# A change to a kernel

A Trainium2 kernel in Tile. Each change is traced through the code before it is run; then its result is given, and at the end why.

## The inputs

The reference program's inputs, by name, type and shape:

~~~text
x: float32 [64, 128, 256]
ctx_1024: float32 [64, 128, 256]
L0_xattn_igate_w: float32 [8, 768]
L0_xattn_igate_b: float32 [8]
L0_xattn_fgate_w: float32 [8, 768]
L0_xattn_fgate_b: float32 [8]
L0_xattn_ln_scale: float32 [256]
L0_ffn_w1: float32 [1024, 256]
L0_ffn_conv_w: float32 [1024, 1, 3]
L0_ffn_conv_b: float32 [1024]
L0_ffn_w2: float32 [256, 1024]
~~~

## The kernel

This version passes the check below. Parts that the changes do not touch are left out, as marked.

~~~python
from contextlib import ExitStack
import concourse.bass as bass
import concourse.tile as tile
from concourse import mybir
from concourse.masks import make_identity
from concourse._compat import with_exitstack
F32 = mybir.dt.float32
BF16 = mybir.dt.bfloat16
F16 = mybir.dt.float16
AF = mybir.ActivationFunctionType
ALU = mybir.AluOpType
AX = mybir.AxisListType
P = 128
D = 256
NH = 8
DH = D // NH
FF = 1024
NC = FF // P
G = 4
N = G * P
J = 2
E4 = 4
MM, MA = 25 * J - 1, 24 * J
M = MM + MA + 3
EPS = 1e-6
LN_EPS = 1e-5
QK_SCALE = 1.0 / DH**0.5
Q = 32
CLIP = 1e-5
TINY = 2.0**-24
MAGIC = 12582912.0
MASK = -1e30
LOWEST = -3.0e38
EXP_LN = "natural_log_exp_and_others"
PE, DVE, ACT, EXP, SILU, POOL, SP = "PE", "DVE", "ACT", "EXP", "SILU", "POOL", "SP"
HOP = 0.2
TABLE = 1.3
LAND = 3.0
RANK = {
# ... lines 40 to 43 left out
class Event:
    def __init__(self):
        self.time, self.waiting = None, []
class Slots:
    def __init__(self, n):
        self.free, self.waiting = n, []
class Thread:
    def __init__(self, rank, gen, time):
        self.rank, self.gen, self.time, self.engine, self.ask = rank, gen, time, None, None
class Issue:
    def __init__(self, to_exp):
        self.free = dict.fromkeys((PE, DVE, ACT, POOL, SP), 0.0)
        self.pending = []
        self.now = 0.0
        self.table, self.burst, self.to_exp = None, False, to_exp
    def spawn(self, rank, gen):
        self.advance(Thread((rank, len(self.pending)), gen, self.now))
    def set(self, event, after=0.0):
        event.time = self.now + after
        waiting, event.waiting = event.waiting, []
        for th in waiting:
            self.wake(th, event.time)
    def give(self, slots, n=1, after=0.0):
        slots.free += n
        slots.waiting.sort(key=lambda w: w[0].rank)
        while slots.waiting and slots.waiting[0][1] <= slots.free:
            th, want = slots.waiting.pop(0)
            slots.free -= want
            self.wake(th, self.now + after)
    def wake(self, th, time):
        if time > th.time:
            th.time, th.engine = time, None
        self.advance(th)
    def advance(self, th):
        outer = self.now
        while True:
# ... lines 80 to 83 left out
            if isinstance(ask, Event):
                if ask.time is None:
                    ask.waiting.append(th)
                    break
                if ask.time > th.time:
                    th.time, th.engine = ask.time, None
            elif isinstance(ask[0], Slots):
                slots, n = ask
                if slots.waiting or slots.free < n:
                    slots.waiting.append((th, n))
                    break
                slots.free -= n
# ... lines 96 to 99 left out
        self.now = outer
    def run(self):
        while self.pending:
            best = None
            for th in self.pending:
                kind = th.ask[0]
                if kind == EXP and self.burst:
                    continue
                engine = ACT if kind in (EXP, SILU) else kind
                start = max(self.free[engine], th.time + (HOP if th.engine != engine else 0.0))
                key = (start, th.rank)
                if best is None or key < best[0]:
                    best = key, th, engine
            (start, _), th, engine = best
            self.pending.remove(th)
            kind, us = th.ask
            if kind in (EXP, SILU) and self.table != kind:
                us += TABLE
                self.table = kind
                if kind == EXP:
                    self.to_exp()
            self.free[engine] = th.time = start + us
            th.engine = engine
            self.advance(th)
# ... lines 124 to 139 left out
):
    nc = tc.nc
    B = x.shape[0]
    NG = B // G
    NB = NG // J
    const = ctx.enter_context(tc.tile_pool(name="const", bufs=1))
    io = ctx.enter_context(tc.tile_pool(name="io", bufs=5))
    work = ctx.enter_context(tc.tile_pool(name="work", bufs=2))
    big = ctx.enter_context(tc.tile_pool(name="big", bufs=1))
    small = ctx.enter_context(tc.tile_pool(name="small", bufs=3))
    dram = ctx.enter_context(tc.tile_pool(name="dram", bufs=1, space=bass.MemoryType.DRAM))
    ps = ctx.enter_context(tc.tile_pool(name="ps", bufs=8, space=bass.MemoryType.PSUM))
    ctx.enter_context(tc.manual_schedule())
    iss = Issue(lambda: nc.scalar.preload_act_table_set(EXP_LN))
    spawn, set_, give = iss.spawn, iss.set, iss.give
    free = {
        "x": 6, "c": 2, "va": 4, "kT": 3, "qT": 3, "xn": 1, "batch": 1, "parts": 1,
# ... lines 157 to 159 left out
    slots = {k: Slots(n) for k, n in free.items()}
    bufs = lambda tag: dict(tag=tag, bufs=free[tag])
    take = lambda tag, n=1: (slots[tag], n)
    drop = lambda tag, n=1, after=0.0: give(slots[tag], n, after)
    E = lambda n: [Event() for _ in range(n)]
    rank = lambda kind, g: g + RANK[kind]
    loaded_x, loaded_c, loaded_v = E(NG), E(NG), E(NG)
    xs, cs, vs = {}, {}, {}
    def load_x(g):
        yield take("x")
        yield SP, 0.55
        xs[g] = io.tile([P, G, D], F32, name=f"x_{g}", **bufs("x"))
        nc.sync.dma_start(xs[g], x[g * G : (g + 1) * G].rearrange("b s d -> s b d"))
        set_(loaded_x[g], LAND)
    def load_c(g):
        yield take("c")
        yield SP, 0.55
        cs[g] = io.tile([P, G, D], F32, name=f"c_{g}", **bufs("c"))
        nc.sync.dma_start(cs[g], cx[g * G : (g + 1) * G].rearrange("b s d -> s b d"))
        set_(loaded_c[g], LAND)
    def load_v(g):
        yield take("va")
        yield POOL, 0.2
        vs[g] = va = io.tile([P, G, NH, DH + 1], F32, name=f"va_{g}", **bufs("va"))
        nc.gpsimd.memset(va[:, :, :, DH : DH + 1], 1.0)
        for b in range(G):
            yield SP, 0.55
            nc.sync.dma_start(
                va[:, b, :, 0:DH], cx[g * G + b].rearrange("s (h d) -> s h d", d=DH)
            )
        set_(loaded_v[g], 2 * LAND)
    ident = const.tile([P, P], F32, name="ident")
    identb = const.tile([P, P], BF16, name="identb")
    identh = const.tile([P, P], F16, name="identh")
    ones = const.tile([P, P], F32, name="ones")
    mhalf = const.tile([P, G], F32, name="mhalf")
    one_col = const.tile([P, 1], F32, name="one_col")
    lnsb = const.tile([P, D], F32, name="lnsb")
    gb = const.tile([P, 2], F32, name="gb")
    cw = const.tile([P, NC, 3], F32, name="cw")
    cb = const.tile([P, NC], F32, name="cb")
    maskb = const.tile([P, 4, Q], BF16, name="maskb")
    have_ident, have_mask, have_images = E(3)
    def basics():
        yield POOL, 1.5
        make_identity(nc, ident)
        yield DVE, 1.5
        nc.vector.memset(mhalf, -0.5)
        nc.vector.memset(one_col, 1.0)
        nc.vector.memset(ones, 1.0)
        nc.vector.tensor_copy(identb, ident)
        nc.vector.tensor_copy(identh, ident)
        set_(have_ident)
    def small_loads():
        yield SP, 1.7
        nc.sync.dma_start(cw, conv_w.rearrange("(c p) o k -> p c (o k)", p=P))
        with nc.allow_non_contiguous_dma(reason="1024 biases, once"):
            nc.sync.dma_start(cb, conv_b.rearrange("(c p) -> p c", p=P))
        nc.sync.dma_start(lnsb, ln_scale.partition_broadcast(P))
    def masks():
        yield POOL, 1.5
        maskf = const.tile([P, 4, Q], F32, name="maskf")
        nc.gpsimd.memset(maskf, 0.0)
        for j in range(P // Q):
            nc.gpsimd.affine_select(
                out=maskf[Q * j : Q * j + Q], in_=maskf[Q * j : Q * j + Q], compare_op=ALU.is_ge,
                fill=MASK, base=0, pattern=[[0, 4], [1, Q]], channel_multiplier=-1,
            )
        yield DVE, 0.2
        nc.vector.tensor_copy(maskb, maskf)
        set_(have_mask)
    right_at = [dram.tile([G, 25 * E4, NH, P], BF16, name=f"right_at_{i}") for i in range(2)]
    left_at = [dram.tile([P, 3, P], BF16, name=f"left_at_{i}") for i in range(2)]
    lefts = [const.tile([M, G, J, P], BF16, name=f"left_{i}") for i in range(2)]
    all_rights = [
        const.tile([M, NH, P], BF16, name=f"right_{i}") for i in range(free["right"])
    ]
    def right_blocks(n):
        rows = right_at[n % 2].rearrange("q r h s -> (q r h s)").rearrange("(p w) -> p w", p=P)
        return rows[:, : 3 * NH * P].rearrange("p (i c) -> p i c", i=3)[:, :, :P]
    def images():
        yield POOL, 4.0
        own_a = const.tile([M, NH, J, 3], F32, name="own_a")
# ... lines 243 to 247 left out
        own_m = const.tile([M, J], F32, name="own_m")
# ... lines 249 to 257 left out
        block = const.tile([M, P // Q], F32, name="block")
# ... lines 259 to 263 left out
        behind = const.tile([M, P // Q], F32, name="behind")
# ... lines 265 to 274 left out
        heads = const.tile([M, NH], F32, name="heads")
# ... lines 276 to 286 left out
        for i, right in enumerate(all_rights):
# ... lines 288 to 304 left out
    gwt = const.tile([P, 4, 2, J, E4 * NH], F32, name="gwt")
    have_gwt = Event()
    def gate_weights():
        yield take("yq")
        yield SP, 1.1
        gw = big.tile([NH, 2, 3 * D], F32, name="gw", **bufs("yq"))
        nc.sync.dma_start(gw[:, 0, :], igate_w)
        nc.sync.dma_start(gw[:, 1, :], fgate_w)
        gb8 = const.tile([NH, 2], F32, name="gb8")
# ... lines 314 to 321 left out
        own8 = const.tile([NH, P // NH, NH], F32, name="own8")
        nc.vector.tensor_copy(own8, ident[:NH, :NH].unsqueeze(1).to_broadcast([NH, P // NH, NH]))
        yield take("ps", 2)
        yield PE, 2.0
        gwp = ps.tile([P, 2, 4, NH], F32, tag="ps", name="gwp")
        gbp = ps.tile([P, 2], F32, tag="ps", name="gbp")
# ... lines 328 to 349 left out
    wabs = const.tile([P, 2], F32, name="wabs")
    wmean = const.tile([P, 2], F32, name="wmean")
    wscale = const.tile([P, 2], F32, name="wscale")
    undo = const.tile([P, 2], F32, name="undo")
    w1T = const.tile([P, D // P, FF], F16, name="w1T")
    w2T = const.tile([P, NC, D], F16, name="w2T")
    have_scales, have_w1, have_w2 = E(3)
    def weights():
        yield take("dm", 2)
        yield ACT, 1.1
        w1f = big.tile([P, NC, D], F32, name="w1f", **bufs("dm"))
        nc.scalar.dma_start(w1f, w1.rearrange("(c p) d -> p c d", p=P))
        w2f = big.tile([P, 2, FF], F32, name="w2f", **bufs("dm"))
        nc.scalar.dma_start(w2f, w2.rearrange("(c p) f -> p c f", p=P))
        landed = Event()
        set_(landed, 4 * LAND)
        yield landed
        yield DVE, 5.0
        for j, wf in enumerate((w1f, w2f)):
            nc.vector.tensor_reduce(
                wabs[:, j : j + 1], wf, AX.XY, ALU.add, apply_absolute_value=True
            )
        yield take("ps")
        yield PE, 0.5
        wps = ps.tile([P, 2], F32, tag="ps", name="wps")
        nc.tensor.matmul(wps, lhsT=ones, rhs=wabs, start=True, stop=True)
        yield DVE, 0.5
        nc.vector.tensor_scalar(wmean, wps, 1.0 / (D * FF), CLIP, ALU.mult, ALU.max)
        nc.vector.reciprocal(wscale, wmean)
        nc.vector.tensor_scalar_mul(undo, wmean, 1.0 / (127.0 * TINY))
        drop("ps")
        set_(have_scales)
        for j, (wf, wT, have) in enumerate(((w1f, w1T, have_w1), (w2f, w2T, have_w2))):
            rows, cols = wf.shape[1], wf.shape[2]
            yield take("u")
            wq = big.tile([P, rows, cols], F16, name=f"wq_{j}", **bufs("u"))
            yield DVE, 1.2
            nc.vector.tensor_scalar(wf, wf, wscale[:, j : j + 1], MAGIC, ALU.mult, ALU.add)
            yield DVE, 1.2
            nc.vector.tensor_scalar(wf, wf, MAGIC, 1.0, ALU.subtract, ALU.min)
            yield DVE, 1.2
            nc.vector.tensor_scalar_max(wq, wf, -1.0)
            drop("dm")
            for k in range(cols // P):
                for c0 in range(0, rows, 4):
                    n = min(4, rows - c0)
                    yield take("ps")
                    yield PE, 0.1 * n
                    tp = ps.tile([P, 4 * P], F16, tag="ps", name=f"wtp_{j}_{k}_{c0}")
                    for c in range(n):
                        nc.tensor.transpose(
                            tp[:, c * P : (c + 1) * P],
                            wq[:, c0 + c, k * P : (k + 1) * P], identh,
                        )
                    yield ACT, 0.5
                    nc.scalar.copy(wT[:, k, c0 * P : (c0 + n) * P], tp[:, : n * P])
                    drop("ps")
            drop("u")
            set_(have)
    def stats(mv, src, name):
        n = src.shape[1]
        st = small.tile([P, n, 6], F32, tag=f"st{n}", name=f"st_{name}")
        for b in range(n):
            nc.vector.bn_stats(st[:, b], src[:, b])
        for b in range(n):
            nc.vector.bn_aggr(mv[:, b], st[:, b])
# ... lines 416 to 418 left out
    def turn(g, src, dst, k, done, count, tag):
        yield take("ps")
        yield PE, 0.95
        tp = ps.tile([P, N], F32, tag="ps", name=f"tp_{dst.name}_{k}")
        for b in range(G):
            nc.tensor.transpose(
                tp[:, b * P : (b + 1) * P], src[:, b, k * P : (k + 1) * P], ident
            )
        count[g] += 1
        if count[g] == 2:
            drop(tag)
        yield ACT, 0.55
        nc.scalar.copy(dst[:, k, :], tp)
        drop("ps")
        set_(done[k])
    def keys(g):
        yield loaded_c[g]
        yield have_ident
        yield take("kT")
        kTs[g] = work.tile([P, 2, N], F32, name=f"kT_{g}", **bufs("kT"))
        for k in range(2):
            spawn(rank("keys", g), turn(g, cs[g], kTs[g], k, have_k[g], turned_c, "c"))
    def queries(g):
        yield loaded_x[g]
        yield have_ident
        mv = small.tile([P, G, 2], F32, tag="mv", name=f"mv_{g}")
        yield DVE, 2.15
        stats(mv, xs[g], f"q{g}")
        yield POOL, 1.7
        ve = small.tile([P, G], F32, tag="ve", name=f"ve_{g}")
        nc.gpsimd.tensor_scalar_add(ve, mv[:, :, 1], LN_EPS)
        rs = small.tile([P, G], F32, tag="rs", name=f"rs_{g}")
        nc.gpsimd.tensor_tensor(rs, ve, mhalf, ALU.pow)
        shift = small.tile([P, G], F32, tag="shift", name=f"shift_{g}")
# ... lines 453 to 455 left out
        xn = work.tile([P, G, D], F32, name=f"xn_{g}", **bufs("xn"))
# ... lines 457 to 463 left out
        qTs[g] = work.tile([P, 2, N], F32, name=f"qT_{g}", **bufs("qT"))
        for k in range(2):
            spawn(rank("queries", g), turn(g, xn, qTs[g], k, have_q[g], turned_q, "xn"))
    have_floor = E(NB)
    have_factor = [E(G) for _ in range(NB)]
    floors, rights = {}, {}
    def batch(n):
# ... lines 471 to 476 left out
        yield take("ps")
        gp = ps.tile([P, 2, P], F32, tag="ps", name=f"gp_{n}")
        for j in range(2):
            yield PE, 2.6
# ... lines 481 to 491 left out
        tile_ = lambda tag, shape, dt=F32: small.tile(shape, dt, tag=tag, name=f"{tag}_{n}", bufs=1)
# ... lines 493 to 498 left out
        nc.scalar.activation(e_, e_, AF.Exp, scale=-1.0)
# ... lines 500 to 547 left out
    def floor_of(n, sums):
        yield take("ps")
        yield PE, 0.3
        mp = ps.tile([P, G, E4, NH], F32, tag="ps", name=f"mp_{n}")
        nc.tensor.transpose(mp.rearrange("p q e h -> p (q e h)"), sums, ident)
        drop("batch")
        floors[n] = floor = small.tile([P, G, J, NH], F32, tag="floor", name=f"floor_{n}", bufs=3)
        yield EXP, 0.2
        nc.scalar.activation(floor, mp[:, :, :J], AF.Exp, scale=-1.0)
        drop("ps")
        yield POOL, 0.3
        nc.gpsimd.tensor_scalar_add(floor, floor, EPS)
        set_(have_floor[n])
    dms = {}
    have_dm = [[E(4) for _ in range(2)] for _ in range(NG)]
    have_c = [E(2) for _ in range(NG)]
    factor_uses = {}
    def decays(g):
        n, e = divmod(g, J)
        yield have_mask
        for pair in range(2):
            yield have_factor[n][2 * pair]
            yield take("dm")
            dms[g, pair] = big.tile([P, 2, 2, 4, P], F32, name=f"dm_{g}_{pair}", **bufs("dm"))
            spawn(rank("weigh", g), weigh(g, pair))
            for b2 in range(2):
                b = 2 * pair + b2
                yield have_factor[n][b]
                for hc in range(2):
                    yield take("ps")
                    spawn(rank("decay", g), decay(g, b, hc))
    def decay(g, b, hc):
        n, e = divmod(g, J)
        right = rights[n, b]
        yield PE, 0.7
        ap = ps.tile([P, 4, P], F32, tag="ps", name=f"ap_{g}_{b}_{hc}")
        nc.tensor.matmul(
            ap, lhsT=lefts[n % 2][:, b, e, :], rhs=right[:, 4 * hc : 4 * hc + 4, :],
            start=True, stop=False,
        )
        for j in range(P // Q):
            at = slice(Q * j, Q * j + Q)
            nc.tensor.matmul(
                ap[at, :, at], lhsT=identb[at, at], rhs=maskb[at], start=False, stop=True
            )
        factor_uses[n, b] = factor_uses.get((n, b), 0) + 1
        if factor_uses[n, b] == 2 * J:
            all_rights.append(right)
            drop("right")
            if b == G - 1:
                drop("left")
        yield EXP, 0.53
        nc.scalar.activation(dms[g, b // 2][:, b % 2, hc], ap, AF.Exp)
        drop("ps")
        set_(have_dm[g][b // 2][2 * (b % 2) + hc])
    def weigh(g, pair):
        for i in range(4):
            yield have_dm[g][pair][i]
        dm, kT, qT = dms[g, pair], kTs[g], qTs[g]
        yield take("ps", 4)
        sc = [
            ps.tile([P, 2, 2, P], F32, tag="ps", name=f"sc_{g}_{pair}_{r}") for r in range(4)
        ]
        yield PE, 2.3
        for b2 in range(2):
            tok = slice((2 * pair + b2) * P, (2 * pair + b2 + 1) * P)
            for hc in range(2):
                for r in range(4):
                    rows = slice(32 * r, 32 * r + 32)
                    nc.tensor.matmul(
                        sc[r][:, b2, hc, :], lhsT=kT[rows, hc, tok],
                        rhs=qT[rows, hc, tok], start=True, stop=True,
                    )
        if pair == 1:
            drop("kT")
            drop("qT")
        for r in range(4):
            yield DVE, 0.62
            d = dm[:, :, :, r, :]
            nc.vector.scalar_tensor_tensor(d, sc[r], QK_SCALE, d, ALU.mult, ALU.mult)
            drop("ps")
        set_(have_c[g][pair])
    hs_, mvh, nvs, dens, xcs, ams, rsx = {}, {}, {}, {}, {}, {}, {}
    have_nv = [E(G) for _ in range(NG)]
    have_h = [E(2) for _ in range(NG)]
    have_am = [E(2) for _ in range(NG)]
    values_done = [0] * NG
    def attend(g):
        yield loaded_v[g]
        for pair in range(2):
            yield have_c[g][pair]
            yield take("h")
            hs_[g, pair] = work.tile([P, 2, NH, DH], F32, name=f"h_{g}_{pair}", **bufs("h"))
            mvh[g, pair] = small.tile([P, 2, 2], F32, tag="mvh", name=f"mvh_{g}_{pair}")
            dens[g, pair] = small.tile([P, 2, NH], F32, tag="den", name=f"den_{g}_{pair}")
            yield take("ps", 2)
            for b2 in range(2):
                spawn(rank("value", g), value(g, 2 * pair + b2))
            spawn(rank("value", g), divide(g, pair))
            spawn(rank("norm", g), norm(g, pair))
    def value(g, b):
        pair, b2 = divmod(b, 2)
        dm, va = dms[g, pair], vs[g]
        yield PE, 2.6
        nvs[g, b] = nv = ps.tile([P, NH, DH + 1], F32, tag="ps", name=f"nv_{g}_{b}")
        for hd in range(NH):
            nc.tensor.matmul(
                nv[:, hd, :], lhsT=dm[:, b2, hd // 4, hd % 4, :],
                rhs=va[:, b, hd, :], start=True, stop=True,
            )
        values_done[g] += 1
        if values_done[g] % 2 == 0:
            drop("dm")
        if values_done[g] == G:
            drop("va")
        yield ACT, 0.25
        nc.scalar.activation(dens[g, pair][:, b2].unsqueeze(2), nv[:, :, DH : DH + 1], AF.Abs)
        set_(have_nv[g][b])
    def divide(g, pair):
        n, e = divmod(g, J)
        for b2 in range(2):
            yield have_nv[g][2 * pair + b2]
        yield have_floor[n]
        den, h = dens[g, pair], hs_[g, pair]
        yield DVE, 0.4
        nc.vector.scalar_tensor_tensor(
            den, den, EPS, floors[n][:, 2 * pair : 2 * pair + 2, e, :], ALU.add, ALU.max
        )
        nc.vector.reciprocal(den, den)
        for b2 in range(2):
            yield DVE, 0.42
            nc.vector.tensor_tensor(
                h[:, b2], nvs[g, 2 * pair + b2][:, :, 0:DH],
                den[:, b2].unsqueeze(2).to_broadcast([P, NH, DH]), ALU.mult,
            )
            drop("ps")
        yield DVE, 1.1
        stats(mvh[g, pair], h.rearrange("p b h d -> p b (h d)"), f"h{g}_{pair}")
        set_(have_h[g][pair])
    def norm(g, pair):
        xt = xs[g]
        yield have_h[g][pair]
        if pair == 0:
            yield take("xc")
            xcs[g] = work.tile([P, G, D], F32, name=f"xc_{g}", **bufs("xc"))
            ams[g] = small.tile([P, G], F32, tag="am", name=f"am_{g}")
            rsx[g] = small.tile([P, G], F32, tag="rsx", name=f"rsx_{g}")
        mv = mvh[g, pair]
        h = hs_[g, pair].rearrange("p b h d -> p b (h d)")
        yield POOL, 1.4
        ve = small.tile([P, 2], F32, tag="ve_h", name=f"ve_h_{g}_{pair}")
        nc.gpsimd.tensor_scalar_add(ve, mv[:, :, 1], LN_EPS)
        rs = small.tile([P, 2], F32, tag="rs_h", name=f"rs_h_{g}_{pair}")
        nc.gpsimd.tensor_tensor(rs, ve, mhalf[:, :2], ALU.pow)
        shift = small.tile([P, 2], F32, tag="shift2", name=f"shift2_{g}_{pair}")
        nc.gpsimd.tensor_tensor(shift, mv[:, :, 0], rs, ALU.mult)
        nc.gpsimd.tensor_scalar_mul(shift, shift, -1.0)
        for b2 in range(2):
            yield ACT, 0.53
            nc.scalar.activation(
                h[:, b2], h[:, b2], AF.Identity,
                bias=shift[:, b2 : b2 + 1], scale=rs[:, b2 : b2 + 1],
            )
        xp = xt[:, 2 * pair : 2 * pair + 2, :]
        yield POOL, 1.25
        nc.gpsimd.tensor_tensor(h, h, lnsb.unsqueeze(1).to_broadcast([P, 2, D]), ALU.mult)
        yield POOL, 1.25
        nc.gpsimd.tensor_tensor(xp, xp, h, ALU.add)
        drop("h")
        mv = small.tile([P, 2, 2], F32, tag="mvx", name=f"mvx_{g}_{pair}")
        yield DVE, 1.1
        stats(mv, xp, f"x{g}_{pair}")
        xc = xcs[g]
        for b2 in range(2):
            b = 2 * pair + b2
            yield ACT, 0.45
            nc.scalar.activation(
                xc[:, b, :], xt[:, b, :], AF.Identity, bias=mv[:, b2, 0:1], scale=-1.0
            )
        yield DVE, 0.62
        nc.vector.tensor_reduce(
            ams[g][:, 2 * pair : 2 * pair + 2], xc[:, 2 * pair : 2 * pair + 2, :], AX.X, ALU.max,
            apply_absolute_value=True,
        )
        yield POOL, 0.9
        ve = small.tile([P, 2], F32, tag="ve_x", name=f"ve_x_{g}_{pair}")
        nc.gpsimd.tensor_scalar_add(ve, mv[:, :, 1], LN_EPS)
        nc.gpsimd.tensor_tensor(rsx[g][:, 2 * pair : 2 * pair + 2], ve, mhalf[:, :2], ALU.pow)
        set_(have_am[g][pair])
    have_xqT, have_row = E(NG), E(NG)
    xqTs, rows1 = {}, {}
    def quantize_x(g):
        for pair in range(2):
# ... lines 741 to 746 left out
        fx = small.tile([P, G], F32, tag="fx", name=f"fx_{g}")
# ... lines 748 to 751 left out
        sx = small.tile([P, G], F32, tag="sx", name=f"sx_{g}")
# ... lines 753 to 756 left out
        xq = work.tile([P, G, D], F16, name=f"xq_{g}", **bufs("xq"))
# ... lines 758 to 764 left out
        xqTs[g] = xqT = work.tile([P, 2, N], F16, name=f"xqT_{g}", **bufs("xqT"))
        yield take("ps")
        yield PE, 1.0
        tp = ps.tile([P, 2, N], F16, tag="ps", name=f"xtp_{g}")
# ... lines 769 to 778 left out
    def spread(col, factor, into, done, g, tag):
        yield take(tag)
        yield take("ps")
        yield PE, 1.5
        bp = ps.tile([P, N], F32, tag="ps", name=f"bp_{tag}_{g}")
        for b in range(G):
            nc.tensor.matmul(
                bp[:, b * P : (b + 1) * P], lhsT=col[:, b : b + 1].to_broadcast([P, P]),
                rhs=ident, start=True, stop=True,
            )
        yield ACT, 0.55
        into[g] = row = work.tile([P, N], F32, name=f"{tag}_{g}", **bufs(tag))
        nc.scalar.mul(row, bp, factor)
        drop("ps")
        set_(done[g])
    us, tops = {}, {}
# ... lines 795 to 798 left out
    def chunk(g, c):
        return us[g, c // 4][:, c // 2 % 2, :, :, c % 2]
    def up(g):
# ... lines 802 to 805 left out
        for c in range(NC):
            if c % 4 == 0:
                yield take("u")
                us[g, c // 4] = big.tile(
                    [P, 2, G, P, 2], F32, name=f"u_{g}_{c // 4}", **bufs("u")
                )
            yield take("ps")
            spawn(rank("hidden", g), hidden(g, c))
    def hidden(g, c):
        yield PE, 0.62
        hp = ps.tile([P, G, P], F32, tag="ps", name=f"hp_{g}_{c}")
        for k in range(2):
            nc.tensor.matmul(
                hp, lhsT=w1T[:, k, c * P : (c + 1) * P], rhs=xqTs[g][:, k, :],
                start=(k == 0), stop=(k == 1),
            )
        yield DVE, 0.61
        nc.vector.tensor_tensor(hp, hp, rows1[g].rearrange("p (b s) -> p b s", s=P), ALU.mult)
        chunks_done[g] += 1
        if chunks_done[g] == NC:
            drop("xqT")
            drop("row")
        t = chunk(g, c)
        yield ACT, 0.74
        nc.scalar.activation(t, hp, AF.Identity, bias=cb[:, c : c + 1], scale=cw[:, c, 1:2])
        yield DVE, 0.66
        nc.vector.scalar_tensor_tensor(
            t[:, :, 1:P], hp[:, :, 0 : P - 1], cw[:, c, 0:1], t[:, :, 1:P], ALU.mult, ALU.add
        )
        yield DVE, 0.66
        nc.vector.scalar_tensor_tensor(
            t[:, :, 0 : P - 1], hp[:, :, 1:P], cw[:, c, 2:3], t[:, :, 0 : P - 1],
            ALU.mult, ALU.add,
        )
        drop("ps")
        set_(have_z[g][c])
    def silu(g):
        for c in range(NC):
            yield have_z[g][c]
        yield silu_turn, 1
        iss.burst = True
        for c in range(NC):
            yield SILU, 0.6
            nc.scalar.activation(chunk(g, c), chunk(g, c), AF.Silu)
            if c % 4 == 3:
                spawn(rank("largest", g), largest(g, c // 4))
        iss.burst = False
        give(silu_turn)
    def largest(g, i):
        yield take("top")
        yield DVE, 2.2
        tops[g, i] = top = work.tile([P, N], F32, name=f"top_{g}_{i}", **bufs("top"))
        nc.vector.tensor_reduce(
            top, us[g, i].rearrange("p c b s k -> p (b s) c k"), AX.XY, ALU.max,
            apply_absolute_value=True,
        )
        set_(have_top[g][i])
    have_row2 = E(NG)
    rows2, f2s, yqs = {}, {}, {}
    def down(g):
# ... lines 866 to 871 left out
        yield take("ps")
        yield PE, 0.95
        tp = ps.tile([P, G, P], F32, tag="ps", name=f"amp_{g}")
# ... lines 875 to 878 left out
        mx = small.tile([P, G], F32, tag="mx", name=f"mx_{g}")
        nc.vector.tensor_reduce(mx, tp, AX.X, ALU.max)
        nc.vector.tensor_scalar_max(mx, mx, CLIP)
        inv = small.tile([P, G], F32, tag="inv2", name=f"inv2_{g}")
# ... lines 883 to 886 left out
        f2s[g] = f2 = small.tile([P, G], F32, tag="f2", name=f"f2_{g}")
# ... lines 888 to 890 left out
        yqs[g] = big.tile([P, NC, N], F16, name=f"yq_{g}", **bufs("yq"))
# ... lines 892 to 900 left out
        for pair in range(2):
            yield take("ps")
            yield PE, 2.7
            po = ps.tile([P, 2, D], F32, tag="ps", name=f"po_{g}_{pair}")
# ... lines 905 to 913 left out
    def result(g, pair, po):
        xt = xs[g][:, 2 * pair : 2 * pair + 2, :]
        yield take("o")
        o = work.tile([P, 2, D], F32, name=f"o_{g}_{pair}", **bufs("o"))
        for b2 in range(2):
# ... lines 919 to 926 left out
        rows = slice(g * G + 2 * pair, g * G + 2 * pair + 2)
# ... lines 928 to 957 left out
_INS = [
# ... lines 959 to 962 left out
_OUTS = [((64, 128, 256), "float32")]
def kernel(**inputs):
# ... lines 965 to 971 left out
    for name in _INS:
        a = _np.ascontiguousarray(inputs[name])
        arrays[f"in_{name}_dram"] = a
        args.append(nc.dram_tensor(f"in_{name}_dram", a.shape, _mybir.dt.from_np(a.dtype), kind="ExternalInput").ap())
    for i, (shape, dtype) in enumerate(_OUTS):
        dt = _mybir.dt.from_np(_np.dtype(dtype))
        args.append(nc.dram_tensor(f"out_{i}_dram", shape, dt, kind="ExternalOutput").ap())
# ... lines 979 to 984 left out
~~~

## The check

Each version is built for the chip and then run in the instruction-level simulator with its race detector on. The run must end, and the outputs must be finite and agree with the reference within bounds. A version can fail by a data race, a semaphore race, a deadlock, NaN or inf, wrong values, a read of memory that it has not written, or a refusal by the build. The simulator fills memory that was never written with NaN and refuses most reads of bytes that still belong to an earlier tile. Tile gives a tile its slot at its first write; tiles of one tag take their slots in the order in which the code first writes them, while other ready work may be reordered; a deadlock over slots is found when the kernel is built.

## Change 1, to the kernel above

~~~diff
--- before.py
+++ after.py
@@ -25,6 +25,7 @@
 EPS = 1e-6
 LN_EPS = 1e-5
 QK_SCALE = 1.0 / DH**0.5
+H = P // 2
 Q = 32
 CLIP = 1e-5
 TINY = 2.0**-24
@@ -34,6 +35,7 @@
 EXP_LN = "natural_log_exp_and_others"
 PE, DVE, ACT, EXP, SILU, POOL, SP = "PE", "DVE", "ACT", "EXP", "SILU", "POOL", "SP"
 HOP = 0.2
+LEAD = 0.0
 TABLE = 1.3
 LAND = 3.0
 RANK = {
@@ -51,7 +53,8 @@
     def __init__(self, rank, gen, time):
         self.rank, self.gen, self.time, self.engine, self.ask = rank, gen, time, None, None
 class Issue:
-    def __init__(self, to_exp):
+    def __init__(self, to_exp, banks):
+        self.banks = [0.0] * banks
         self.free = dict.fromkeys((PE, DVE, ACT, POOL, SP), 0.0)
         self.pending = []
         self.now = 0.0
@@ -101,18 +104,26 @@
     def run(self):
         while self.pending:
             best = None
+            self.banks.sort()
+            short = [th.rank for th in self.pending if sum(th.ask[2:]) > len(self.banks)]
+            first_short = min(short) if short else None
             for th in self.pending:
-                kind = th.ask[0]
+                kind, n = th.ask[0], sum(th.ask[2:])
                 if kind == EXP and self.burst:
+                    continue
+                if n and short and th.rank >= first_short:
                     continue
                 engine = ACT if kind in (EXP, SILU) else kind
                 start = max(self.free[engine], th.time + (HOP if th.engine != engine else 0.0))
-                key = (start, th.rank)
+                if n:
+                    start = max(start, self.banks[n - 1] + HOP)
+                key = (start + LEAD * th.rank[0], th.rank)
                 if best is None or key < best[0]:
-                    best = key, th, engine
-            (start, _), th, engine = best
+                    best = key, th, engine, start
+            _, th, engine, start = best
             self.pending.remove(th)
-            kind, us = th.ask
+            kind, us = th.ask[:2]
+            del self.banks[: sum(th.ask[2:])]
             if kind in (EXP, SILU) and self.table != kind:
                 us += TABLE
                 self.table = kind
@@ -150,7 +161,7 @@
     dram = ctx.enter_context(tc.tile_pool(name="dram", bufs=1, space=bass.MemoryType.DRAM))
     ps = ctx.enter_context(tc.tile_pool(name="ps", bufs=8, space=bass.MemoryType.PSUM))
     ctx.enter_context(tc.manual_schedule())
-    iss = Issue(lambda: nc.scalar.preload_act_table_set(EXP_LN))
+    iss = Issue(lambda: nc.scalar.preload_act_table_set(EXP_LN), 8)
     spawn, set_, give = iss.spawn, iss.set, iss.give
     free = {
         "x": 6, "c": 2, "va": 4, "kT": 3, "qT": 3, "xn": 1, "batch": 1, "parts": 1,
@@ -160,7 +171,9 @@
     slots = {k: Slots(n) for k, n in free.items()}
     bufs = lambda tag: dict(tag=tag, bufs=free[tag])
     take = lambda tag, n=1: (slots[tag], n)
-    drop = lambda tag, n=1, after=0.0: give(slots[tag], n, after)
+    drop = lambda tag, n=1, after=0.0: (
+        iss.banks.extend([iss.now] * n) if tag == "ps" else give(slots[tag], n, after)
+    )
     E = lambda n: [Event() for _ in range(n)]
     rank = lambda kind, g: g + RANK[kind]
     loaded_x, loaded_c, loaded_v = E(NG), E(NG), E(NG)
@@ -179,14 +192,15 @@
         set_(loaded_c[g], LAND)
     def load_v(g):
         yield take("va")
-        yield POOL, 0.2
-        vs[g] = va = io.tile([P, G, NH, DH + 1], F32, name=f"va_{g}", **bufs("va"))
+        yield POOL, 0.3
+        vs[g] = va = io.tile([P, G, NH + 4, DH + 1], F32, name=f"va_{g}", **bufs("va"))
         nc.gpsimd.memset(va[:, :, :, DH : DH + 1], 1.0)
         for b in range(G):
-            yield SP, 0.55
-            nc.sync.dma_start(
-                va[:, b, :, 0:DH], cx[g * G + b].rearrange("s (h d) -> s h d", d=DH)
-            )
+            values = cx[g * G + b].rearrange("s (h d) -> s h d", d=DH)
+            yield SP, 1.4
+            nc.sync.dma_start(va[:, b, 0:NH, 0:DH], values)
+            yield SP, 0.6
+            nc.sync.dma_start(va[H:, b, NH:, 0:DH], values[0:H, 4:NH])
         set_(loaded_v[g], 2 * LAND)
     ident = const.tile([P, P], F32, name="ident")
     identb = const.tile([P, P], BF16, name="identb")
@@ -198,7 +212,7 @@
     gb = const.tile([P, 2], F32, name="gb")
     cw = const.tile([P, NC, 3], F32, name="cw")
     cb = const.tile([P, NC], F32, name="cb")
-    maskb = const.tile([P, 4, Q], BF16, name="maskb")
+    maskb = const.tile([Q, NH, Q], BF16, name="maskb")
     have_ident, have_mask, have_images = E(3)
     def basics():
         yield POOL, 1.5
@@ -218,13 +232,12 @@
         nc.sync.dma_start(lnsb, ln_scale.partition_broadcast(P))
     def masks():
         yield POOL, 1.5
-        maskf = const.tile([P, 4, Q], F32, name="maskf")
+        maskf = const.tile([Q, NH, Q], F32, name="maskf")
         nc.gpsimd.memset(maskf, 0.0)
-        for j in range(P // Q):
-            nc.gpsimd.affine_select(
-                out=maskf[Q * j : Q * j + Q], in_=maskf[Q * j : Q * j + Q], compare_op=ALU.is_ge,
-                fill=MASK, base=0, pattern=[[0, 4], [1, Q]], channel_multiplier=-1,
-            )
+        nc.gpsimd.affine_select(
+            out=maskf, in_=maskf, compare_op=ALU.is_ge, fill=MASK, base=0,
+            pattern=[[0, NH], [1, Q]], channel_multiplier=-1,
+        )
         yield DVE, 0.2
         nc.vector.tensor_copy(maskb, maskf)
         set_(have_mask)
@@ -321,8 +334,7 @@
         yield have_ident
         own8 = const.tile([NH, P // NH, NH], F32, name="own8")
         nc.vector.tensor_copy(own8, ident[:NH, :NH].unsqueeze(1).to_broadcast([NH, P // NH, NH]))
-        yield take("ps", 2)
-        yield PE, 2.0
+        yield PE, 2.0, 2
         gwp = ps.tile([P, 2, 4, NH], F32, tag="ps", name="gwp")
         gbp = ps.tile([P, 2], F32, tag="ps", name="gbp")
         nc.tensor.matmul(
@@ -355,11 +367,11 @@
     w2T = const.tile([P, NC, D], F16, name="w2T")
     have_scales, have_w1, have_w2 = E(3)
     def weights():
-        yield take("dm", 2)
+        yield take("u", 2)
         yield ACT, 1.1
-        w1f = big.tile([P, NC, D], F32, name="w1f", **bufs("dm"))
+        w1f = big.tile([P, NC, D], F32, name="w1f", **bufs("u"))
         nc.scalar.dma_start(w1f, w1.rearrange("(c p) d -> p c d", p=P))
-        w2f = big.tile([P, 2, FF], F32, name="w2f", **bufs("dm"))
+        w2f = big.tile([P, 2, FF], F32, name="w2f", **bufs("u"))
         nc.scalar.dma_start(w2f, w2.rearrange("(c p) f -> p c f", p=P))
         landed = Event()
         set_(landed, 4 * LAND)
@@ -369,8 +381,7 @@
             nc.vector.tensor_reduce(
                 wabs[:, j : j + 1], wf, AX.XY, ALU.add, apply_absolute_value=True
             )
-        yield take("ps")
-        yield PE, 0.5
+        yield PE, 0.5, 1
         wps = ps.tile([P, 2], F32, tag="ps", name="wps")
         nc.tensor.matmul(wps, lhsT=ones, rhs=wabs, start=True, stop=True)
         yield DVE, 0.5
@@ -381,20 +392,19 @@
         set_(have_scales)
         for j, (wf, wT, have) in enumerate(((w1f, w1T, have_w1), (w2f, w2T, have_w2))):
             rows, cols = wf.shape[1], wf.shape[2]
-            yield take("u")
-            wq = big.tile([P, rows, cols], F16, name=f"wq_{j}", **bufs("u"))
+            yield take("dm")
+            wq = big.tile([P, rows, cols], F16, name=f"wq_{j}", **bufs("dm"))
             yield DVE, 1.2
             nc.vector.tensor_scalar(wf, wf, wscale[:, j : j + 1], MAGIC, ALU.mult, ALU.add)
             yield DVE, 1.2
             nc.vector.tensor_scalar(wf, wf, MAGIC, 1.0, ALU.subtract, ALU.min)
             yield DVE, 1.2
             nc.vector.tensor_scalar_max(wq, wf, -1.0)
-            drop("dm")
+            drop("u")
             for k in range(cols // P):
                 for c0 in range(0, rows, 4):
                     n = min(4, rows - c0)
-                    yield take("ps")
-                    yield PE, 0.1 * n
+                    yield PE, 0.1 * n, 1
                     tp = ps.tile([P, 4 * P], F16, tag="ps", name=f"wtp_{j}_{k}_{c0}")
                     for c in range(n):
                         nc.tensor.transpose(
@@ -404,10 +414,9 @@
                     yield ACT, 0.5
                     nc.scalar.copy(wT[:, k, c0 * P : (c0 + n) * P], tp[:, : n * P])
                     drop("ps")
-            drop("u")
+            drop("dm")
             set_(have)
-    def stats(mv, src, name):
-        n = src.shape[1]
+    def stats(mv, src, n, name):
         st = small.tile([P, n, 6], F32, tag=f"st{n}", name=f"st_{name}")
         for b in range(n):
             nc.vector.bn_stats(st[:, b], src[:, b])
@@ -417,8 +426,7 @@
     kTs, qTs = {}, {}
     turned_c, turned_q = [[0] * NG for _ in range(2)]
     def turn(g, src, dst, k, done, count, tag):
-        yield take("ps")
-        yield PE, 0.95
+        yield PE, 0.88, 1
         tp = ps.tile([P, N], F32, tag="ps", name=f"tp_{dst.name}_{k}")
         for b in range(G):
             nc.tensor.transpose(
@@ -443,7 +451,7 @@
         yield have_ident
         mv = small.tile([P, G, 2], F32, tag="mv", name=f"mv_{g}")
         yield DVE, 2.15
-        stats(mv, xs[g], f"q{g}")
+        stats(mv, xs[g], G, f"q{g}")
         yield POOL, 1.7
         ve = small.tile([P, G], F32, tag="ve", name=f"ve_{g}")
         nc.gpsimd.tensor_scalar_add(ve, mv[:, :, 1], LN_EPS)
@@ -474,10 +482,10 @@
             for k in range(2):
                 yield have_k[g][k]
                 yield have_q[g][k]
-        yield take("ps")
-        gp = ps.tile([P, 2, P], F32, tag="ps", name=f"gp_{n}")
         for j in range(2):
-            yield PE, 2.6
+            yield PE, 2.6, 1 - j
+            if j == 0:
+                gp = ps.tile([P, 2, P], F32, tag="ps", name=f"gp_{n}")
             for e, g in enumerate(groups):
                 for k in range(4):
                     src = qTs[g] if k < 2 else kTs[g]
@@ -546,8 +554,7 @@
             nc.sync.dma_start(right[:MM], right_at[n % 2][q, :MM])
             set_(have_factor[n][q], LAND)
     def floor_of(n, sums):
-        yield take("ps")
-        yield PE, 0.3
+        yield PE, 0.3, 1
         mp = ps.tile([P, G, E4, NH], F32, tag="ps", name=f"mp_{n}")
         nc.tensor.transpose(mp.rearrange("p q e h -> p (q e h)"), sums, ident)
         drop("batch")
@@ -559,7 +566,7 @@
         nc.gpsimd.tensor_scalar_add(floor, floor, EPS)
         set_(have_floor[n])
     dms = {}
-    have_dm = [[E(4) for _ in range(2)] for _ in range(NG)]
+    have_dm = [[E(3) for _ in range(2)] for _ in range(NG)]
     have_c = [E(2) for _ in range(NG)]
     factor_uses = {}
     def decays(g):
@@ -568,121 +575,162 @@
         for pair in range(2):
             yield have_factor[n][2 * pair]
             yield take("dm")
-            dms[g, pair] = big.tile([P, 2, 2, 4, P], F32, name=f"dm_{g}_{pair}", **bufs("dm"))
+            dms[g, pair] = big.tile([P, 4, 6, H], F32, name=f"dm_{g}_{pair}", **bufs("dm"))
             spawn(rank("weigh", g), weigh(g, pair))
-            for b2 in range(2):
-                b = 2 * pair + b2
-                yield have_factor[n][b]
-                for hc in range(2):
-                    yield take("ps")
-                    spawn(rank("decay", g), decay(g, b, hc))
-    def decay(g, b, hc):
-        n, e = divmod(g, J)
-        right = rights[n, b]
-        yield PE, 0.7
-        ap = ps.tile([P, 4, P], F32, tag="ps", name=f"ap_{g}_{b}_{hc}")
-        nc.tensor.matmul(
-            ap, lhsT=lefts[n % 2][:, b, e, :], rhs=right[:, 4 * hc : 4 * hc + 4, :],
-            start=True, stop=False,
-        )
-        for j in range(P // Q):
-            at = slice(Q * j, Q * j + Q)
-            nc.tensor.matmul(
-                ap[at, :, at], lhsT=identb[at, at], rhs=maskb[at], start=False, stop=True
-            )
+            for b2 in range(3):
+                if b2 < 2:
+                    yield have_factor[n][2 * pair + b2]
+                spawn(rank("decay", g), decay(g, pair, b2) if b2 < 2 else decay_low(g, pair))
+    def used(n, b):
         factor_uses[n, b] = factor_uses.get((n, b), 0) + 1
         if factor_uses[n, b] == 2 * J:
-            all_rights.append(right)
+            all_rights.append(rights[n, b])
             drop("right")
             if b == G - 1:
                 drop("left")
+    def decay(g, pair, b2):
+        n, e = divmod(g, J)
+        b = 2 * pair + b2
+        yield PE, 0.62, 1
+        ap = ps.tile([P, NH, H], F32, tag="ps", name=f"ap_{g}_{b}")
+        nc.tensor.matmul(
+            ap, lhsT=lefts[n % 2][:, b, e, :], rhs=rights[n, b][:, :, H:], start=True, stop=False
+        )
+        for j in range(2):
+            at = slice(H + Q * j, H + Q * j + Q)
+            nc.tensor.matmul(
+                ap[at, :, Q * j : Q * j + Q], lhsT=identb[:Q, :Q], rhs=maskb, start=False, stop=True
+            )
+        used(n, b)
         yield EXP, 0.53
-        nc.scalar.activation(dms[g, b // 2][:, b % 2, hc], ap, AF.Exp)
+        nc.scalar.activation(
+            dms[g, pair][:, :, 2 * b2 : 2 * b2 + 2, :].rearrange("p r c s -> p c r s"),
+            ap.rearrange("p (c r) s -> p c r s", c=2), AF.Exp,
+        )
         drop("ps")
-        set_(have_dm[g][b // 2][2 * (b % 2) + hc])
+        set_(have_dm[g][pair][b2])
+    def decay_low(g, pair):
+        n, e = divmod(g, J)
+        yield PE, 0.75, 1
+        ap = ps.tile([P, 2, 4, H], F32, tag="ps", name=f"apl_{g}_{pair}")
+        for b2 in range(2):
+            b = 2 * pair + b2
+            for hc in range(2):
+                nc.tensor.matmul(
+                    ap[H * hc : H * hc + H, b2], lhsT=lefts[n % 2][:, b, e, :H],
+                    rhs=rights[n, b][:, 4 * hc : 4 * hc + 4, :H], start=True, stop=False,
+                )
+            for j in range(P // Q):
+                col = Q * (j % 2)
+                nc.tensor.matmul(
+                    ap[Q * j : Q * j + Q, b2, :, col : col + Q], lhsT=identb[:Q, :Q],
+                    rhs=maskb[:, :4], start=False, stop=True,
+                )
+            used(n, b)
+        yield EXP, 0.53
+        nc.scalar.activation(
+            dms[g, pair][:, :, 4:6, :].rearrange("p r b s -> p b r s"), ap, AF.Exp
+        )
+        drop("ps")
+        set_(have_dm[g][pair][2])
     def weigh(g, pair):
-        for i in range(4):
+        for i in range(3):
             yield have_dm[g][pair][i]
         dm, kT, qT = dms[g, pair], kTs[g], qTs[g]
-        yield take("ps", 4)
-        sc = [
-            ps.tile([P, 2, 2, P], F32, tag="ps", name=f"sc_{g}_{pair}_{r}") for r in range(4)
-        ]
-        yield PE, 2.3
+        yield PE, 1.8, 4
+        sc = [ps.tile([P, 6, H], F32, tag="ps", name=f"sc_{g}_{pair}_{r}") for r in range(4)]
         for b2 in range(2):
-            tok = slice((2 * pair + b2) * P, (2 * pair + b2 + 1) * P)
+            t0 = (2 * pair + b2) * P
             for hc in range(2):
                 for r in range(4):
                     rows = slice(32 * r, 32 * r + 32)
                     nc.tensor.matmul(
-                        sc[r][:, b2, hc, :], lhsT=kT[rows, hc, tok],
-                        rhs=qT[rows, hc, tok], start=True, stop=True,
+                        sc[r][:, 2 * b2 + hc, :], lhsT=kT[rows, hc, t0 : t0 + P],
+                        rhs=qT[rows, hc, t0 + H : t0 + P], start=True, stop=True,
+                    )
+        for b2 in range(2):
+            low = slice((2 * pair + b2) * P, (2 * pair + b2) * P + H)
+            for hc in range(2):
+                for r in range(4):
+                    rows = slice(32 * r, 32 * r + 32)
+                    nc.tensor.matmul(
+                        sc[r][H * hc : H * hc + H, 4 + b2, :], lhsT=kT[rows, hc, low],
+                        rhs=qT[rows, hc, low], start=True, stop=True,
                     )
         if pair == 1:
             drop("kT")
             drop("qT")
         for r in range(4):
-            yield DVE, 0.62
-            d = dm[:, :, :, r, :]
+            yield DVE, 0.5
+            d = dm[:, r]
             nc.vector.scalar_tensor_tensor(d, sc[r], QK_SCALE, d, ALU.mult, ALU.mult)
             drop("ps")
         set_(have_c[g][pair])
     hs_, mvh, nvs, dens, xcs, ams, rsx = {}, {}, {}, {}, {}, {}, {}
-    have_nv = [E(G) for _ in range(NG)]
+    have_nv = [E(2) for _ in range(NG)]
     have_h = [E(2) for _ in range(NG)]
     have_am = [E(2) for _ in range(NG)]
-    values_done = [0] * NG
     def attend(g):
         yield loaded_v[g]
+        yield have_floor[g // J]
         for pair in range(2):
             yield have_c[g][pair]
             yield take("h")
             hs_[g, pair] = work.tile([P, 2, NH, DH], F32, name=f"h_{g}_{pair}", **bufs("h"))
             mvh[g, pair] = small.tile([P, 2, 2], F32, tag="mvh", name=f"mvh_{g}_{pair}")
-            dens[g, pair] = small.tile([P, 2, NH], F32, tag="den", name=f"den_{g}_{pair}")
-            yield take("ps", 2)
-            for b2 in range(2):
-                spawn(rank("value", g), value(g, 2 * pair + b2))
+            dens[g, pair] = small.tile([P, 2, 2, 4], F32, tag="den", name=f"den_{g}_{pair}")
+            spawn(rank("value", g), value(g, pair))
             spawn(rank("value", g), divide(g, pair))
             spawn(rank("norm", g), norm(g, pair))
-    def value(g, b):
-        pair, b2 = divmod(b, 2)
+    def value(g, pair):
         dm, va = dms[g, pair], vs[g]
-        yield PE, 2.6
-        nvs[g, b] = nv = ps.tile([P, NH, DH + 1], F32, tag="ps", name=f"nv_{g}_{b}")
-        for hd in range(NH):
-            nc.tensor.matmul(
-                nv[:, hd, :], lhsT=dm[:, b2, hd // 4, hd % 4, :],
-                rhs=va[:, b, hd, :], start=True, stop=True,
-            )
-        values_done[g] += 1
-        if values_done[g] % 2 == 0:
-            drop("dm")
-        if values_done[g] == G:
+        yield PE, 4.7, 2
+        nvs[g, pair] = nv = [
+            ps.tile([P, 2, 4, DH + 1], F32, tag="ps", name=f"nv_{g}_{pair}_{i}") for i in range(2)
+        ]
+        for b2 in range(2):
+            b = 2 * pair + b2
+            for r in range(4):
+                for hc in range(2):
+                    at = slice(H * hc, H * hc + H)
+                    nc.tensor.matmul(
+                        nv[hc][:H, b2, r, :], lhsT=dm[at, r, 4 + b2, :],
+                        rhs=va[at, b, r + 8 * hc, :], start=True, stop=True,
+                    )
+        for b2 in range(2):
+            b = 2 * pair + b2
+            for r in range(4):
+                for hc in range(2):
+                    nc.tensor.matmul(
+                        nv[hc][H:, b2, r, :], lhsT=dm[:, r, 2 * b2 + hc, :],
+                        rhs=va[:, b, r + 4 * hc, :], start=True, stop=True,
+                    )
+        drop("dm")
+        if pair == 1:
             drop("va")
-        yield ACT, 0.25
-        nc.scalar.activation(dens[g, pair][:, b2].unsqueeze(2), nv[:, :, DH : DH + 1], AF.Abs)
-        set_(have_nv[g][b])
+        for hc in range(2):
+            yield ACT, 0.25
+            nc.scalar.activation(dens[g, pair][:, :, hc], nv[hc][:, :, :, DH], AF.Abs)
+        set_(have_nv[g][pair])
     def divide(g, pair):
         n, e = divmod(g, J)
-        for b2 in range(2):
-            yield have_nv[g][2 * pair + b2]
-        yield have_floor[n]
+        yield have_nv[g][pair]
         den, h = dens[g, pair], hs_[g, pair]
         yield DVE, 0.4
+        flat = den.rearrange("p b c r -> p b (c r)")
         nc.vector.scalar_tensor_tensor(
-            den, den, EPS, floors[n][:, 2 * pair : 2 * pair + 2, e, :], ALU.add, ALU.max
-        )
-        nc.vector.reciprocal(den, den)
-        for b2 in range(2):
+            flat, flat, EPS, floors[n][:, 2 * pair : 2 * pair + 2, e, :], ALU.add, ALU.max
+        )
+        nc.vector.reciprocal(flat, flat)
+        for hc in range(2):
             yield DVE, 0.42
             nc.vector.tensor_tensor(
-                h[:, b2], nvs[g, 2 * pair + b2][:, :, 0:DH],
-                den[:, b2].unsqueeze(2).to_broadcast([P, NH, DH]), ALU.mult,
+                h[:, :, 4 * hc : 4 * hc + 4], nvs[g, pair][hc][:, :, :, 0:DH],
+                den[:, :, hc].unsqueeze(3).to_broadcast([P, 2, 4, DH]), ALU.mult,
             )
             drop("ps")
         yield DVE, 1.1
-        stats(mvh[g, pair], h.rearrange("p b h d -> p b (h d)"), f"h{g}_{pair}")
+        stats(mvh[g, pair], h.rearrange("p b h d -> p b (h d)"), 2, f"h{g}_{pair}")
         set_(have_h[g][pair])
     def norm(g, pair):
         xt = xs[g]
@@ -716,7 +764,7 @@
         drop("h")
         mv = small.tile([P, 2, 2], F32, tag="mvx", name=f"mvx_{g}_{pair}")
         yield DVE, 1.1
-        stats(mv, xp, f"x{g}_{pair}")
+        stats(mv, xp, 2, f"x{g}_{pair}")
         xc = xcs[g]
         for b2 in range(2):
             b = 2 * pair + b2
@@ -763,8 +811,7 @@
         drop("xc")
         yield take("xqT")
         xqTs[g] = xqT = work.tile([P, 2, N], F16, name=f"xqT_{g}", **bufs("xqT"))
-        yield take("ps")
-        yield PE, 1.0
+        yield PE, 1.0, 1
         tp = ps.tile([P, 2, N], F16, tag="ps", name=f"xtp_{g}")
         for k in range(2):
             for b in range(G):
@@ -778,8 +825,7 @@
         set_(have_xqT[g])
     def spread(col, factor, into, done, g, tag):
         yield take(tag)
-        yield take("ps")
-        yield PE, 1.5
+        yield PE, 1.5, 1
         bp = ps.tile([P, N], F32, tag="ps", name=f"bp_{tag}_{g}")
         for b in range(G):
             nc.tensor.matmul(
@@ -809,10 +855,9 @@
                 us[g, c // 4] = big.tile(
                     [P, 2, G, P, 2], F32, name=f"u_{g}_{c // 4}", **bufs("u")
                 )
-            yield take("ps")
             spawn(rank("hidden", g), hidden(g, c))
     def hidden(g, c):
-        yield PE, 0.62
+        yield PE, 0.62, 1
         hp = ps.tile([P, G, P], F32, tag="ps", name=f"hp_{g}_{c}")
         for k in range(2):
             nc.tensor.matmul(
@@ -869,8 +914,7 @@
         top0, top1 = tops[g, 0], tops[g, 1]
         yield DVE, 0.6
         nc.vector.tensor_tensor(top0, top0, top1, ALU.max)
-        yield take("ps")
-        yield PE, 0.95
+        yield PE, 0.95, 1
         tp = ps.tile([P, G, P], F32, tag="ps", name=f"amp_{g}")
         for b in range(G):
             nc.tensor.transpose(tp[:, b, :], top0[:, b * P : (b + 1) * P], ident)
@@ -899,8 +943,7 @@
                 drop("u")
         drop("row2")
         for pair in range(2):
-            yield take("ps")
-            yield PE, 2.7
+            yield PE, 2.7, 1
             po = ps.tile([P, 2, D], F32, tag="ps", name=f"po_{g}_{pair}")
             for b2 in range(2):
                 b = 2 * pair + b2
~~~

### Trace

1. The hunks, in order.
- `H = 64`, `LEAD = 0.0`.
- `Issue`: eight PSUM release times in `banks`; a PE ask carries its bank count; `drop("ps")` appends to `banks`.
- `load_v`: `va` becomes `[P, G, 12, 33]`, with a second DMA into `va[H:, b, NH:, 0:DH]`.
- `maskb`, `maskf`: `[32, 8, 32]`, one `affine_select`.
- `gate_weights`, `weights`, `turn`, `batch`, `floor_of`, `quantize_x`, `spread`, `up`/`hidden`, `down`: `take("ps")` folded into the PE ask. `weights` swaps tags `dm` and `u`.
- `stats` takes `n`.
- `decays`, `decay`, `decay_low`, `used`: `dm` is `[P, 4, 6, 64]`; tiles `ap`, `apl`.
- `weigh`: `sc[r]` is `[P, 6, 64]`.
- `attend`, `value`, `divide`: `nv[hc]` is `[P, 2, 4, 33]`, `den` is `[P, 2, 2, 4]`, `have_floor` moves up.

The rest of `advance`, `batch`, `down`, `gate_weights`, `images`, `kernel`, `quantize_x`, `queries`, `result` and the `free` counts of `dm` and `u` are left out.

2. Bank model. Can the issue loop stall? A thread asking for more than `len(self.banks)` is short, and bank askers ranked at or after it are skipped, so `self.banks[n - 1]` is in range. It is enough that holders can finish without a bank. `turn`, `decay`, `decay_low`, `weigh`, `hidden`, `spread`, `floor_of` go on to ACT or DVE and drop. `value` holds 2 banks that `divide` drops, and `divide` formerly waited on `have_floor[n]`, which needs a bank; `yield have_floor[g // J]` now stands in `attend` before any spawn. During a burst EXP holders are skipped, but SILU asks need no bank. `batch` asks `1 - j`: 1, then 0. Counts: `weigh` takes 4 and drops 4, `value` takes 2 and `divide` drops 2. All balance.

3. Tags in `weights`. `take("u", 2)` needs two slots; each group allocates `us[g, 0]` and `us[g, 1]` before `silu` reads them, so `u` has at least 2. One `drop("u")` per j returns both. Sizes: `w1f`, `w2f`, `us` are 8192 bytes; `wq` is 4096; `dm` falls from 8192 to 6144. `va` grows from 4·8·33·4 = 4224 to 6336 bytes, ×4 slots = +8448, against −2048 per `dm` slot. The total cannot be formed.

4. `va`. The memset covers column 32 of all 12 slots on 128 partitions. DMA 2 writes partitions 64–127, slots 8–11, from tokens 0–63, heads 4–7: both sides `[64, 4, 32]`. Partitions 0–63 of slots 8–11, columns 0–31, stay unwritten. Does anything read them? `va[at, b, r + 8 * hc, :]`: hc=0 reads partitions 0–63, slots 0–3; hc=1 reads partitions 64–127, slots 8–11. Both are written.

5. Mask. On partitions 0–31 the select keeps column − partition ≥ 0, for 8 heads. `identb[:Q, :Q]` and `maskb` both start at partition 0; outputs start at 0, 32, 64 or 96, which sets the column tile.

6. `decay`. `ap` is 8·64·4 = 2048 bytes, one bank. The `start=True` matmul writes all 128 partitions, queries 64–127. Masks: j=0 partitions 64–95, columns 0–31; j=1 partitions 96–127, columns 32–63: the diagonal blocks. Their bits are set, so they add. The exp writes `dm[:, r, 2*b2 + c, :]` from head 4c + r.

7. `decay_low`: does the second group destroy the first? `ap` is 2·4·64·4 = 2048 bytes. The Trainium skill, PSUM — Partial Sum Buffer, states that a starting matmul clears the written-bits, not the data, of its bank on the quadrants it writes. b2=0: hc=0 clears quadrants 0–1 and writes columns 0–255; hc=1 clears quadrants 2–3 only. Masks j=0..3 land at columns 0, 32, 0, 32 of each head, on set bits: partitions 64–95 hold keys 0–31, so `col = 0` is the diagonal. b2=1 clears bits again, after b2=0 is finished, since matmuls complete in program order. Data in columns 0–255 stays. The exp fills `dm[:, r, 4 + b2, :]`. `used(n, b)` is called once by `decay` and once by `decay_low` per e: 4 = `2 * J`, always after the matmuls that read `rights[n, b]`.

8. `weigh`. `sc[r]` is 1536 bytes. Row tile 32r always writes `sc[r]`, in both loops. Slots 0–3 get 128 keys × queries 64–127, head 4hc + r, matching step 6. Slots 4–5 get keys 0–63 × queries 0–63 on partitions 64hc onward, matching step 7. All six slots are covered before `d = dm[:, r]` is scaled.

9. `value`: do two row tiles write one bank? The same PSUM page warns that writes from different row tiles of one tiling mode into one bank and quadrant collide. First loop: hc=0 reads partitions 0–63 and writes `nv[0][:H]`; hc=1 reads partitions 64–127 and writes `nv[1][:H]`. Two live tiles, two banks. Second loop uses all 128 rows and writes `nv[hc][H:]`, quadrants 2–3. The last low matmul (`nv[1]`, quadrants 0–1) is followed by a write to `nv[0]`, quadrants 2–3, then `nv[1]`, quadrants 2–3. Bank and quadrant never coincide across row tiles. In `decay`, `decay_low` every operand starts at partition 0, so all share one row position.

10. Values. b2=1, r=3, hc=1, low: `dm[64:128, 3, 5, :]` is head 7, keys 0–63; `va[64:128, b, 11]` is head 7, tokens 0–63. High: `dm[:, 3, 3, :]` with `va[:, b, 7]`, head 7. Keys 64–127 against queries 0–63 are dropped; the causal mask made those weights zero. Each tile is 2·4·33·4 = 1056 bytes, wholly written.

11. `den`. The Abs writes `dens[:, :, hc]`, `[P, 2, 4]`, from PSUM for both hc before `set_(have_nv[g][pair])`. `flat` orders heads c·4 + r, as `floors` does. `tensor_tensor` has one PSUM input, and `h[:, :, 4hc:4hc+4]` covers all 8 heads. ACT finishes both banks before `divide` reads them, through `den`. `stats` gets 4, 2, 2, equal to the former `src.shape[1]`.

12. Weighing. No step led to a failure. The riskiest new access is the pair of 64-row matmuls in `value`, closed by `nv[hc][:H, b2, r, :]` putting each row tile in its own bank; next is the restart in `decay_low`, closed by the masks standing inside the `b2` loop. What remains open is SBUF growth, with 8448 bytes from `va` less the `dm` saving, and slot order under the swapped tags. The forecast is a pass.

Verdict before the run: it passes the check (chance of passing: 77 in 100).

### Result

The version deadlocked.

~~~text
DeadlockException: Deadlock detected!
Tile kT_12_5465 (needed by I-5551, InstTensorCopy from kernel.py::439) is waiting for a slot of tag 'kT' of pool 'work' (bufs=3); all of that tag's slots are held by kT_10_4372, kT_11_5014, kT_9_3825.
Tile tp_kT_12_5465_1_5568 (needed by I-5569, InstMatmult from kernel.py::432) is waiting for a slot of tag 'ps' of pool 'ps' (bufs=8); all of that tag's slots are held by hp_8_0_5519, hp_8_1_5531, hp_8_2_5536, hp_8_3_5564, mp_5_5522, tp_kT_12_5465_0_5510, tp_qT_12_5542_0_5546, tp_qT_12_5542_1_5555.
Tile c_14_5576 (needed by I-5577, InstDMACopy from kernel.py::191) is waiting for a slot of tag 'c' of pool 'io' (bufs=2); all of that tag's slots are held by c_12_4647, c_13_5350.
If the tiles on a line above must be live at the same time, raise bufs= for their tag or give some of them another tag.
  line 1022, in kernel: with _tile.TileContext(nc) as tc:
~~~

## Trying a fix

The `kT` line is the root: the ACT copy I-5551 for kT_12 waits, and kT_9, kT_10 and kT_11 fill all three slots. `keys(12)` passed `take("kT")`, so the issue model had counted one of them free. `weigh` drops `kT` and `qT` at `pair == 1`, whether or not pair 0 was issued. The change folded the four banks into `yield PE, 1.8, 4`; equal starts are settled by `th.rank`, whose second part, `len(self.pending)`, is no spawn order. Pair 1 can pass a waiting pair 0, very likely in group 9, whose remaining reads then stand behind the blocked copy. The `ps` and `c` lines follow from that. A release must count both pairs; forcing an order would disturb the whole schedule. `drop("va")` and `drop("left")` carry the same slip and get counts too.

~~~diff
--- before.py
+++ after.py
@@ -570,4 +570,5 @@
     have_c = [E(2) for _ in range(NG)]
     factor_uses = {}
+    weighed, valued = [0] * NG, [0] * NG
     def decays(g):
         n, e = divmod(g, J)
@@ -587,5 +588,5 @@
             all_rights.append(rights[n, b])
             drop("right")
-            if b == G - 1:
+            if all(factor_uses.get((n, i), 0) == 2 * J for i in range(G)):
                 drop("left")
     def decay(g, pair, b2):
@@ -658,5 +659,6 @@
                         rhs=qT[rows, hc, low], start=True, stop=True,
                     )
-        if pair == 1:
+        weighed[g] += 1
+        if weighed[g] == 2:
             drop("kT")
             drop("qT")
@@ -707,5 +709,6 @@
                     )
         drop("dm")
-        if pair == 1:
+        valued[g] += 1
+        if valued[g] == 2:
             drop("va")
         for hc in range(2):
~~~

Each slot is now given back once, after the last matmul that reads the tile has been issued, so no copy into `kT` can precede a read of the tile it replaces. No tile grows. A later release delays only loads and turns, and `weigh` needs none of those. The risk is that pairs may still pass each other: `norm` takes `xc` only for pair 0, and small tags with three slots are not counted by the model. Chance of passing: 72 in 100.

The patched version stopped with an error in the simulator.

~~~text
RuntimeError: Attempt to read from psum tensor ap_0_0_624 but that data is in the middle of an accumulation group. 
~~~

### A second try, on top of the first

The kernel now builds, so the slot deadlock is gone, and a second fault that it hid shows. The message names ap_0_0, the `decay` tile of group 0, batch 0. Its first matmul writes all 128 partitions with `start=True, stop=False`. The old loop then ran four masks with `stop=True`, one per quadrant, and so closed the group everywhere. The change keeps masks only for `H + Q * j`, j = 0 and 1, that is partitions 64 to 127. Partitions 0 to 63 hold keys 0 to 63 against later queries and need no mask, so nothing ends their group before the Exp reads `ap`. The repair needs a stop on quadrants 0 and 1. Splitting the matmul by halves gives it without reopening a closed group. `decay_low` masks all four quadrants for each `b2` and needs no repair.

~~~diff
--- before.py
+++ after.py
@@ -595,7 +595,10 @@
         yield PE, 0.62, 1
         ap = ps.tile([P, NH, H], F32, tag="ps", name=f"ap_{g}_{b}")
-        nc.tensor.matmul(
-            ap, lhsT=lefts[n % 2][:, b, e, :], rhs=rights[n, b][:, :, H:], start=True, stop=False
-        )
+        for half in range(2):
+            keys_at = slice(H * half, H * half + H)
+            nc.tensor.matmul(
+                ap[keys_at], lhsT=lefts[n % 2][:, b, e, keys_at],
+                rhs=rights[n, b][:, :, H:], start=True, stop=(half == 0),
+            )
         for j in range(2):
             at = slice(H + Q * j, H + Q * j + Q)
~~~

The lower half opens and closes in one matmul; the upper half stays open until masks j = 0 and 1 close quadrants 2 and 3. The second start clears written-bits only on the quadrants it writes, so the lower data stays. `decay_low` already uses this 64-column form. Each output is 64 by 512 within one bank, and no slot or issue order changes. What weighs against it is that values, races and the new `value` layout have not yet been run to the end. Chance of passing: 84 in 100.

The patched version passed the check.

The runs confirm that the deadlock is gone and that the accumulation message went with the split; the patched version was not run on a chip. The patch cures the fault for the check and keeps both halves of the change. It gives up earlier `kT`, `qT`, `va` and `left` releases. No run tested one count alone, and no printed line shows the order in which the pairs of group 9 were issued. "must count both pairs" is too strong: a forced order would serve. "delays only loads and turns" is not shown: `left` likely gates `batch`, whose lines are partly left out. `norm` still lets only `pair == 0` make `xcs[g]`.

## Why change 1 failed

A tag of the issue model can safely be dropped only where no reader of the tile can come to stand behind the next first write to that slot, on its queue or through a chain of other waits. The rule comes from the code: otherwise the next write can be issued ahead of a reader that it must wait for. If that reader stands behind the blocked write, on a queue whose written order `tc.manual_schedule()` keeps or through a chain of other waits, it is never reached. Here `tc.manual_schedule()` makes each engine issue its instructions in the order in which the kernel wrote them.

The passing kernel has the same `if pair == 1:` in `weigh`. Likely `take("ps", 4)` and the `take("ps")` in `decays`, queued by `if slots.waiting or slots.free < n`, kept pair 0 ahead. This is not shown: `give` also sorts the waiting threads by rank, and the entries of `RANK` are left out.

The second rule is the simulator's: after matmuls like these, a read is refused while the data it reads is, as the message puts it, in the middle of an accumulation group; here the group lacked, on quadrants 0 and 1, its `stop=True`. Four masks, one per quadrant, supplied it before the change. The PSUM page says that on the chip the closing flag has no observable effect, and the second start clears written-bits only on the quadrants it writes, so there the split alters no value; it only ends the simulator's refusal.

On a chip. The build stops while the instructions are being ordered, so no program exists and nothing reaches a chip.

The trace in hindsight. Step 2 asked "Can the issue loop stall?" and ended "All balance." It counted `ps` asks against `ps` drops. It assumed that the model's other drops still followed the last reader.

Step 8 walked `weigh` without visiting `if pair == 1: drop("kT")`, printed as context in the hunk that removes `take("ps", 4)`. No step listed the ordering lost with that take or with the one in `decays`, or asked whether `key = (start + LEAD * th.rank[0], th.rank)` puts pair 0 before pair 1. Steps 9 and 10 likewise passed over `values_done[g] == G` becoming `if pair == 1:` for `va`. Step 7 counted the uses of `rights[n, b]` but not whether the last batch finishes last, which `if b == G - 1: drop("left")` needs.

Step 12 looked for a slot-order fault "under the swapped tags" `dm` and `u`; the message names other tags.

Step 6 noted that the first matmul of `decay` writes all 128 partitions and that the masks cover 64–127, but did not ask which matmul closes the group on partitions 0–63. The second run stopped there.

To carry over. When a change alters how a kernel's own issue model queues or breaks ties between threads, check every release keyed on an index such as `if pair == 1`. Unless some line forces the other readers of that tile to be issued before the slot is written again, or the release counts them, the build can deadlock. When a change removes matmuls from an accumulation group, check that each quadrant the group opened is still closed before it is read.
